# A change to a kernel

A Trainium2 kernel in raw Bass. Each change is traced through the code before it is run; then its result is given, and at the end why.

## The inputs

From the reference program:

~~~python
kernel_name = 'mk_gnn_ffn_d2_gnn_r16_6e0166'
~~~

The reference program's inputs, by name, type and shape:

~~~text
x: float32 [6250, 256]
src: int32 [100000]
dst: int32 [100000]
edge_attr_64: float32 [100000, 64]
edge_weight: float32 [100000]
L0_gnn_w_self: float32 [256, 256]
L0_gnn_w_neigh: float32 [256, 256]
L0_ffn_sW1: float32 [256, 256]
L0_ffn_sb1: float32 [256]
L0_ffn_sW2: float32 [256, 128]
L0_ffn_sb2: float32 [128]
L0_ffn_sW3: float32 [128, 256]
L0_ffn_sb3: float32 [256]
L0_ffn_eW1: float32 [4, 256, 128]
L0_ffn_eb1: float32 [4, 128]
L0_ffn_eW2: float32 [4, 128, 64]
L0_ffn_eb2: float32 [4, 64]
L0_ffn_eW3: float32 [4, 64, 256]
L0_ffn_eb3: float32 [4, 256]
L0_ffn_gW: float32 [256, 4]
L0_ffn_gb: float32 [4]
L1_gnn_u: float32 [64, 128]
L1_gnn_W1: float32 [448, 512]
L1_gnn_b1: float32 [512]
L1_gnn_W2: float32 [512, 256]
L1_gnn_b2: float32 [256]
L1_ffn_Wg: float32 [8, 256]
L1_ffn_bg: float32 [8]
L1_ffn_W1: float32 [8, 1024, 256]
L1_ffn_b1: float32 [8, 1024]
L1_ffn_W2: float32 [8, 256, 1024]
L1_ffn_b2: float32 [8, 256]
~~~

## The kernel

This version passes the check below. Parts that the changes do not touch are left out, as marked.

~~~python
import concourse.bass as bass
from concourse import mybir
from contextlib import ExitStack
import itertools
import math
P = 128
D = 256
N = 6250
NT = -(-N // P)
NP = NT * P
G = 7
NG = NT // G
E = 100000
RUN = 4
NC = -(-E // (P * RUN)) * RUN
EP = NC * P
PAD_KEY = NP
NB = NT + 1
RUNS = NC // RUN
SLOTS = 7
ITS = RUNS // SLOTS
assert ITS * SLOTS == RUNS
QC = 112
QJ = NC // QC
COL_PARTS = ((0, 4), (4, QJ))
IDX_PARTS = (0, 3, SLOTS)
HALF_B = 25
X_PARTS = ((0, 1), (1, 3), (3, NG))
assert QC * QJ == NC
STEP4 = 16
HALF4 = 4
NI4 = -(-(-(-E // (P * RUN)) + NT - 1) // STEP4) * STEP4
IJ = -(-NI4 // P)
AHEAD = 4
COUNT_ITS = 7
FIRST = 96
RANKS = 4
UNTIL = 200
# ... lines 39 to 44 stand in the diff
assert NRANK >= NT + 1
EA = 64
ER = EA + 2
RING = 8
assert NC + P <= 2 * 512
NX = 8
HX = 1024
W = 2 * P
NWIDE = -(-(2 * NP - NX * (W - 1)) // W)
NBLK = (2 * NP - NWIDE * W + NX * (P - 1)) // P
NBLK += NBLK % 2
NTAB = NWIDE + 2 + NBLK + 2
SPARE = NBLK + 2 - (2 * NP - NWIDE * W) // P
assert NWIDE % 2 == 0 and SPARE * P >= 2 * W and W == D
CAP = NP + P
ED = D + 1 + NX
assert NG % 2 == 1
# ... lines 62 to 68 left out
ds = bass.ds
class Chain:
    def __init__(self, engine, sem, base=0):
        self.engine, self.sem, self.base, self.n = engine, sem, base, 0
    def add(self, instruction):
        self.n += 1
        instruction.then_inc(self.sem, 1)
    def sync(self):
        self.engine.wait_ge(self.sem, self.base + self.n)
def wide(v, n):
    return v[:, :].unsqueeze(2).to_broadcast([P, G, n])
# ... lines 80 to 82 left out
assert sum(PAIRS, ()) == sum(FOURS, ()) == tuple(range(G))
XN_PARTS = (range(0, 4), range(4, G))
assert NB % 5 == 0
HALVES = ((0, 4 * P), (4 * P, G * P))
SC = 28
# ... lines 88 to 91 left out
QUARTERS = NC // SC // NG
assert QUARTERS == 4 and QUARTERS * SC * NG == NC and 4 * SC // EACH == 28
assert NC % (2 * SC) == 0 and SC % EACH == 0 and 2 * SC % (TURNS * EACH) == 0
H5_BASE, A5_BASE, T5_BASE = NG * 4, NG * 2, NG * 2
def build(nc, a, out):
    ctx = ExitStack()
    def sb(name, shape, dt=f32, scope=None):
        return (scope or ctx).enter_context(nc.sbuf_tensor(name, shape, dt))
    def sem(name):
        return ctx.enter_context(nc.semaphore(name))
    def dram(name, shape, dt=f32):
        return nc.dram_tensor(name, shape, dt, kind="Internal").ap()
    with ctx:
        xn_d = dram("xn_rows", [NP, D])
# ... lines 106 to 111 stand in the diff
        iota_r = sb("iota_r", [P, P])
        upper = sb("upper", [P, P])
        ones = sb("ones", [P, P])
        xr = sb("xr", [P, NT, D])
        rstd = sb("rstd", [P, NT])
        nmr = sb("nmr", [P, NT])
        sd = sb("sd", [P, G])
        eps = sb("eps", [P, 1])
        early = ctx.enter_context(ExitStack())
        pos_i = sb("pos_i", [P, NC], i32, early)
        acc = sb("acc", [P, NB, D], f32, early)
        s_const = sem("constants")
        s_x = [sem(f"x_loaded{g}") for g in range(len(X_PARTS))]
        s_dst = sem("dst_loaded")
# ... lines 126 to 146 left out
        def alone(engine):
            engine.sem_inc(s_turn, 1)
        def normalise(dve, own, x, g, ln, s_var, s_sd, s_rstd):
            nc.vector.memset(ln["nil"][:, 2:3], 0.0)
            for k in range(G):
                last = nc.vector.bn_stats(ln["stats"][:, k, :], x[:, ds(g * G + k, 1), :].squeeze(1))
# ... lines 153 to 165 left out
        def banks(first, width):
            return psum[:, first:first + -(-width // 512), :].rearrange("p b n -> p (b n)")[:, 0:width]
        def top_two(own, gt, g1, rev, n):
            for v, o, eq, sc, key, src in (("v1", "o1", "eq", "sc", "k1", "g"), ("v2", "o2", "eq2", "sc2", "k2", "g2")):
# ... lines 170 to 176 left out
                own.add(nc.vector.tensor_tensor(gt[sc][:, :, :], gt[eq][:, :, :], rev[:, 0:n].unsqueeze(1).to_broadcast([P, G, n]), ALU.mult))
# ... lines 178 to 189 left out
        with ExitStack() as ph:
            it_src = sb("it_src", [P, NC], i32, ph)
            dst_c = sb("dst_c", [P, NC], f32, ph)
            w_c = sb("w_c", [P, NC], f32, ph)
            rows = sb("rows", [P, SLOTS * RUN, D], f32, ph)
            shared = sb("shared", [P, 5 * QJ * P], f32, ph)
            hot = shared[:, 0:RING * RUN * P].rearrange("p (u c n) -> p u c n", u=RING, c=RUN)
            raw_f = shared[0:QC, 0:3 * QJ * P].rearrange("p (n j e) -> p n j e", n=3, j=QJ)
            raw_i = shared[0:QC, 3 * QJ * P:5 * QJ * P].bitcast(i32).rearrange("p (n j e) -> p n j e", n=2, j=QJ)
            idx = sb("idx", [P, SLOTS * RUN], i32, ph)
            tile_b0 = sb("tile_b0", [P, NI4 + AHEAD], f32, ph)
            row_i = sb("row_i", [1, 4, NI4 + AHEAD], i32, ph)
            row4_i = sb("row4_i", [1, 2, NI4 + P], i32, ph)
            iota_i = sb("iota_i", [P, P], i32, ph)
            dst_i = sb("dst_i", [P, NC], i32, ph)
            src_i = sb("src_i", [P, NC], i32, ph)
            dst_f = sb("dst_f", [P, NC], f32, ph)
            src_f = sb("src_f", [P, NC], f32, ph)
            junk = sb("junk", [P, NC], f32, ph)
            junk2 = sb("junk2", [P, NC], f32, ph)
# ... lines 210 to 225 left out
            ddif = sb("ddif", [P, NT], f32, ph)
            geq = sb("geq", [P, IJ, NT], f32, ph)
            prod = sb("prod", [P, IJ, NT], f32, ph)
# ... lines 229 to 239 left out
            kb = sb("kb", [P, NC], f32, ph)
            halves = [j[:, :].bitcast(bf16).rearrange("p (h c) -> p h c", h=2) for j in (junk, junk2)]
            kept = psum[:, RING - 2:RING, :].rearrange("p b n -> p (b n)")
            mask, iota_p = kept[:, 0:NC], kept[:, NC:NC + P]
            rank, pos = dst_f, sb("pos", [P, NC], f32, ph)
            def bank(u):
                return u if u < RING - 2 else u - AHEAD
            def evicted(u):
                return u + 1 + AHEAD if bank(u) in (RING - 2 - AHEAD, RING - 1 - AHEAD) else u + 1
# ... lines 249 to 257 left out
            with nc.Block() as block:
                @block.sync
                def _(sp):
# ... lines 261 to 268 left out
                    for g in range(NG):
                        for h, tiles in enumerate(XN_PARTS):
                            sp.wait_ge(s_xn, g * G + tiles[-1] + 1)
                            first = (g * G + tiles[0]) * P
                            sp.dma_start(xn_d[first:first + len(tiles) * P, :].rearrange("(t p) d -> p t d", p=P),
                                         xn_st[:, tiles[0]:tiles[-1] + 1, :]).then_inc(s_xst[h], 16)
                    sp.sem_inc(s_free0, SLOTS)
                    sp.wait_ge(s_row, 1)
                    with sp.Fori(0, ITS) as it:
                        for u in range(SLOTS):
                            done = sp.value_load(row_i[0:1, 3, ds(it * SLOTS + u, 1)], min_val=1, max_val=NI4 + RING)
                            sp.wait_ge(s_mm, done)
                            sp.sem_inc(s_free0, 1)
                    sp.wait_ge(s_row, 2)
                    sp.dma_start(item_d.unsqueeze(0), row4_i[:, :, :]).then_inc(s_rst, 16)
                    sp.wait_ge(s_rst, 16)
                @block.gpsimd
                def _(pool):
                    own = Chain(pool, s_const)
                    own.add(pool.memset(ident[:, :], 0.0))
                    own.add(pool.memset(ones[:, :], 1.0))
# ... lines 290 to 296 left out
                    own.add(pool.affine_select(out=ident[:, :], in_=ident[:, :], compare_op=ALU.not_equal,
                                               fill=1.0, base=0, pattern=[[-1, P]], channel_multiplier=1))
                    own.add(pool.affine_select(out=upper[:, :], in_=ones[:, :], compare_op=ALU.is_gt,
# ... lines 300 to 303 left out
                    with pool.Fori(0, ITS) as it:
                        for u in range(SLOTS):
# ... lines 306 to 310 left out
                            for c in range(u * RUN, (u + 1) * RUN):
# ... lines 312 to 315 left out
                def _(act):
                    act.wait_ge(s_own, 2)
                    act.wait_ge(s_const, 7)
                    act.dma_start(xd_d[NX * CAP:NX * CAP + SPARE * P, :].rearrange("(r p) d -> p r d", p=P),
                                  zero[:, :].unsqueeze(1).to_broadcast([P, SPARE, ED])).then_inc(s_xdz, 16)
# ... lines 321 to 324 left out
                    def normalised(g):
                        act.wait_ge(s_ln, g + 1)
                        for h, tiles in enumerate(XN_PARTS):
                            if g > 0:
                                act.wait_ge(s_xst[h], 16 * g)
                            for k in tiles:
# ... lines 331 to 339 left out
                    def indices(part, first):
                        c0, c1 = IDX_PARTS[part] * RUN, IDX_PARTS[part + 1] * RUN
                        nc.scalar.activation(idx[:, c0:c1], it_src[:, ds(first + c0, c1 - c0)], ACT.Copy).then_inc(s_idx, 1)
# ... lines 343 to 357 left out
                    def weigh(it, u):
                        act.wait_ge(s_const, 1)
                        act.wait_ge(s_gat[u], it * (16 * RUN) + 16 * RUN)
                        for c in range(RUN):
                            row = rows[:, u * RUN + c, :]
                            last = nc.scalar.activation(row, row, ACT.Copy, scale=w_c[:, ds((it * SLOTS + u) * RUN + c, 1)])
                        last.then_inc(s_got, 1)
                    with act.Fori(0, COUNT_ITS) as it:
                        for u in range(SLOTS):
                            weigh(it, u)
                            if u + 1 in IDX_PARTS:
                                indices(IDX_PARTS.index(u + 1) - 1, (it + 1) * (SLOTS * RUN))
                            source_count(it * SLOTS + u + 1)
                    with act.Fori(COUNT_ITS, ITS - 1) as it:
                        for u in range(SLOTS):
                            weigh(it, u)
                            if u + 1 in IDX_PARTS:
                                indices(IDX_PARTS.index(u + 1) - 1, (it + 1) * (SLOTS * RUN))
# ... lines 376 to 379 left out
                def _(dve):
                    own = Chain(dve, s_own)
                    dve.sem_inc(s_acc, RING)
# ... lines 383 to 392 left out
                    own.add(nc.vector.memset(row_i[:, :, NI4:NI4 + AHEAD], 1))
                    own.add(nc.vector.memset(row4_i[:, :, NI4:NI4 + P], 0))
                    own.add(nc.vector.memset(tile_b0[:, NI4:NI4 + AHEAD], 0.0))
# ... lines 396 to 401 left out
                    dve.sem_inc(s_sgn, 1)
                    def columns(n, to):
                        for h, (j0, j1) in enumerate(COL_PARTS):
                            dve.wait_ge(s_et, 2 * n + h + 1)
                            here = psum[:, 2 * n + h, 0:(j1 - j0) * QC]
                            if n == 0:
                                last = nc.vector.tensor_scalar(to[:, j0 * QC:j1 * QC], here, float(NP - 1), None, ALU.min)
                            else:
                                last = nc.vector.tensor_copy(to[:, j0 * QC:j1 * QC], here)
                            last.then_inc(s_ec, 1)
                    for g in range(NG):
# ... lines 413 to 422 left out
                        dve.sem_inc(s_var, 1)
# ... lines 424 to 442 left out
                    def item_tables(runs_per_item):
# ... lines 444 to 458 left out
                        own.add(nc.vector.tensor_tensor(geq[:, :, :], iend[:, 0:NT].unsqueeze(1).to_broadcast([P, IJ, NT]),
                                                        item_f[:, :].unsqueeze(2).to_broadcast([P, IJ, NT]), ALU.is_le))
# ... lines 461 to 464 left out
                        own.add(nc.vector.tensor_tensor(ddif[:, :], dif[:, 1:NB], dif[:, 0:NT], ALU.subtract))
                        own.sync()
                        own.add(nc.vector.tensor_tensor(prod[:, :, :], geq[:, :, :],
                                                        ddif[:, :].unsqueeze(1).to_broadcast([P, IJ, NT]), ALU.mult))
# ... lines 469 to 473 left out
                        own.add(nc.vector.tensor_scalar(tab[:, 1, :], tab[:, 1, :], float(RUNS - 1), None, ALU.min))
# ... lines 475 to 477 left out
                    own.add(nc.vector.tensor_scalar(upper_half, upper_half, float(NC), 0.5, ALU.add, ALU.mult))
                    own.sync()
                    dve.sem_inc(s_cum, 1)
# ... lines 481 to 483 left out
                    item_tables(P * RUN)
                    own.add(nc.vector.tensor_scalar(sev_i[:, :], tab[:, 1, :], 9363.0, None, ALU.mult))
                    own.add(nc.vector.tensor_tensor(upto[:, :, :], item_f[:, :].unsqueeze(2).to_broadcast([P, IJ, NB]),
                                                    c0_i[:, 0:NB].unsqueeze(1).to_broadcast([P, IJ, NB]), ALU.subtract))
# ... lines 488 to 492 left out
                    own.add(nc.vector.tensor_tensor(upto[:, :, :], upto[:, :, :], ni[:, :].unsqueeze(1).to_broadcast([P, IJ, NB]), ALU.min))
# ... lines 494 to 500 left out
                    dve.sem_inc(s_tab, 1)
# ... lines 502 to 506 left out
                    dve.sem_inc(s_row, 1)
# ... lines 508 to 512 left out
                    def table(row, at):
                        return nc.values_load_multi_w_load_instructions(
                            row_i[0:1, row, ds(at, AHEAD)], [mybir.EngineType.DVE], min_val=row, max_val=NB - 1 if row == 0 else RUNS,
                            skip_runtime_bounds_check_because="tiles and runs are clamped to the last")[1]
                    def onehots(i, u, run):
                        dve.wait_ge(s_mm, i + 1)
                        nc.vector.scalar_tensor_tensor(
                            hot[:, u, :, :], iota_p.unsqueeze(1).to_broadcast([P, RUN, P]), tile_b0[:, ds(i, 1)],
                            dst_c[:, ds((run - 1) * RUN, RUN)].unsqueeze(2).to_broadcast([P, RUN, P]), ALU.add, ALU.is_equal).then_inc(s_hot, 1)
                    def products(first, half):
                        tiles = table(0, first + half * AHEAD)
                        runs = table(1, first + half * AHEAD + AHEAD)
                        for k in range(AHEAD):
                            u = half * AHEAD + k
                            onehots(first + u + AHEAD, (u + AHEAD) % RING, runs[k])
                            dve.wait_ge(s_mm, first + u + RING + 1)
                            dve.wait_ge(s_acc, first + u + RING)
                            there = acc[:, ds(tiles[k], 1), :].squeeze(1)
                            nc.vector.tensor_tensor(there, there, psum[:, bank(u), 0:D], ALU.add).then_inc(s_acc, 1)
                    runs = table(1, 0)
# ... lines 533 to 537 left out
                    dve.wait_ge(s_acc, RING + FIRST)
# ... lines 539 to 543 left out
                    dve.sem_inc(s_cum, 1)
# ... lines 545 to 551 left out
                    dve.sem_inc(s_tab, 1)
# ... lines 553 to 555 left out
                    dve.sem_inc(s_row, 1)
                    dve.sem_inc(s_rank, 1)
# ... lines 558 to 580 left out
                def _(pe):
                    pe.sem_inc(s_mm, RING)
# ... lines 583 to 595 left out
                    nc.tensor.matmul(psum[:, 6, 0:NB + 1], ones[:, :], cum[:, 0, :], start=True, stop=True).then_inc(s_off, 1)
                    pe.wait_ge(s_ec, 6)
                    def in_rows(bank, kinds):
                        for n, k in enumerate(kinds):
                            for j in range(IJ):
                                at = (n * IJ + j) * P
# ... lines 602 to 609 left out
                    def products(it):
                        for half in range(2):
                            at = it * RING + half * AHEAD
                            slots = nc.values_load_multi_w_load_instructions(
                                row_i[0:1, 2, ds(at, AHEAD)], [mybir.EngineType.PE], min_val=0, max_val=(SLOTS - 1) * RUN,
                                skip_runtime_bounds_check_because="a slot is a run's number modulo SLOTS")[1]
                            for k in range(AHEAD):
                                u = half * AHEAD + k
                                pe.wait_ge(s_hot, it * RING + u + 1)
                                pe.wait_ge(s_acc, it * RING + evicted(u))
                                run = pe.value_load(row_i[0:1, 1, ds(at + k, 1)], min_val=1, max_val=RUNS)
                                pe.wait_ge(s_got, run)
                                for c in range(RUN):
                                    last = nc.tensor.matmul(psum[:, bank(u), 0:D], hot[:, u, c, :], rows[:, ds(slots[k] + c, 1), :].squeeze(1),
                                                            start=c == 0, stop=c == RUN - 1)
                                last.then_inc(s_mm, 1)
# ... lines 626 to 644 left out
        with ExitStack() as ph3:
# ... lines 646 to 710 left out
            with nc.Block() as block:
                @block.sync
                def _(sp):
# ... lines 714 to 716 left out
                    for dst, src in (
# ... lines 718 to 726 left out
                        (b3[4:5, :], a["sb3"].unsqueeze(0)),
                        (gw[:, :, :], a["gW"].rearrange("(c p) n -> p c n", p=P)),
                        (gb[:, :], a["gb"].unsqueeze(0)),
                        (b1[:, 0:2], a["sb1"].rearrange("(m p) -> p m", p=P)),
                        (b1[:, 2:6], a["eb1"].rearrange("e p -> p e")),
                        (b2[:, 0:1], a["sb2"].unsqueeze(1)),
# ... lines 733 to 738 left out
                    with sp.Fori(0, NC // SC // 2 - 1) as it:
# ... lines 740 to 744 left out
                def _(pool):
# ... lines 746 to 756 left out
                    def behind_dense(g, first, k):
                        if k in (0, 2) and not first:
# ... lines 759 to 780 left out
                    def scatter(g, first):
                        for q in range(QUARTERS):
# ... lines 783 to 785 left out
                            at = ds(g * (QUARTERS * SC) + q * SC, SC)
                            pool.tensor_copy(sidx[:, h, :], pos_i[:, at]).then_inc(s_side, 1)
                            pool.wait_ge(s_side, g * QUARTERS + q + 1)
                            alone(pool)
                            for c in range(SC):
                                batch = (q * SC + c) // EACH
                                turn = batch % TURNS
                                if c % EACH == 0:
                                    behind_dense(g, first, batch)
                                    if not (first and batch < TURNS):
                                        pool.wait_ge(s_sca[turn], (g * (QUARTERS // 2 * PER_TURN) + batch // TURNS) * (16 * EACH))
                                        alone(pool)
                                pool.indirect_dma_start(
                                    out=edges_d, out_offset=bass.IndirectOffsetOnAxis(ap=sidx[:, h, c:c + 1], axis=0),
                                    in_=stage[:, h, c, :], in_offset=None).then_inc(s_sca[turn], 16)
                    scatter(0, True)
                    with pool.Fori(1, NG) as g:
                        scatter(g, False)
                    for turn in range(TURNS):
                        pool.wait_ge(s_sca[turn], 16 * EACH * PER_TURN * (NC // SC // 2))
                @block.scalar
                def _(act):
                    act.wait_ge(s_w3, 16 * 18)
                    act.wait_ge(s_c3, 7)
                    act.sem_inc(s_t2, 1)
                    act.sem_inc(s_hx, 1)
                    with act.Fori(0, NG) as g:
                        act.wait_ge(s_const, 1)
                        act.wait_ge(s_t2, g * 2 + 1)
                        for j, ks in enumerate(PAIRS):
                            for k in ks:
                                t = g * G + k
                                nc.scalar.activation(xs[:, k, 0:D], xr[:, ds(t, 1), :].squeeze(1), ACT.Identity,
                                                     bias=nmr[:, ds(t, 1)], scale=rstd[:, ds(t, 1)])
                                last = nc.scalar.activation(xs[:, k, D:2 * D], acc[:, ds(t, 1), :].squeeze(1), ACT.Copy)
# ... lines 821 to 833 left out
                        for ks in FOURS:
                            for k in ks:
                                last = nc.scalar.activation(xs[:, k, 0:D], xr[:, ds(g * G + k, 1), :].squeeze(1), ACT.Identity,
# ... lines 837 to 853 left out
                        for ks in FOURS:
                            for k in ks:
                                last = nc.scalar.activation(xs[:, k, 0:D], xr[:, ds(g * G + k, 1), :].squeeze(1), ACT.Identity,
# ... lines 857 to 865 left out
                def _(pe):
                    pe.wait_ge(s_w3, 16 * 18)
                    pe.wait_ge(s_c3, 7)
                    pe.sem_inc(s_x2, 1)
                    pe.sem_inc(s_hc5, 1)
                    with pe.Fori(0, NG) as g:
                        def transposes(j):
# ... lines 873 to 875 left out
                            for k in PAIRS[j]:
                                for c in range(4):
                                    last = nc.tensor.transpose(psum[:, 4 + k % 4, c * P:(c + 1) * P], xs[:, k, c * P:(c + 1) * P], ident[:, :])
                            last.then_inc(s_t1, 1)
                        def products(j):
                            pe.wait_ge(s_t1c, g * 4 + j + 1)
                            for k in PAIRS[j]:
                                for c in range(4):
                                    w = (w_self if c < 2 else w_neigh)[:, c % 2, :]
                                    last = nc.tensor.matmul(psum[:, k // 2, k % 2 * D:(k % 2 + 1) * D], tT[:, k % 4, c, :], w,
                                                            start=c == 0, stop=c == 3)
                            last.then_inc(s_gnn, 1)
# ... lines 888 to 896 left out
                        products(0)
                        transposes(2)
                        products(1)
                        transposes(3)
                        products(2)
                        products(3)
                        for r, ks in enumerate(FOURS):
                            pe.wait_ge(s_y, g * 2 + r + 1)
                            for k in ks:
                                for c in range(2):
                                    at = k % 2 * D + c * P
                                    last = nc.tensor.transpose(psum[:, 4 + k // 2, at:at + P], xs[:, k, c * P:(c + 1) * P], ident[:, :])
# ... lines 909 to 914 left out
                        def logits(ks):
                            for k in ks:
# ... lines 917 to 919 left out
                                last = nc.tensor.matmul(psum[:, 0, k * 4:k * 4 + 4], ones[0:1, :], gb[:, :], start=False, stop=True)
# ... lines 921 to 940 left out
                        for n, (c0, c1) in enumerate(HALVES):
                            for k in range(c0 // P, c1 // P):
                                last = nc.tensor.transpose(psum[0:5, n, k * P - c0:(k + 1) * P - c0], cf[:, k, :], ident[:, :])
# ... lines 944 to 951 left out
                        for ks in FOURS:
                            for k in ks:
                                there = psum[:, 4 + k // 2, k % 2 * D:(k % 2 + 1) * D]
                                for m in range(3):
                                    nc.tensor.matmul(there, h2[:, m, k * P:(k + 1) * P], w3[:, m, :], start=m == 0, stop=False)
                                last = nc.tensor.matmul(there, cfT[:, k * P:(k + 1) * P], b3[:, :], start=False, stop=True)
                            last.then_inc(s_y3, 1)
                        for r, ks in enumerate(FOURS):
                            pe.wait_ge(s_a5, g * 2 + r + 1)
                            for k in ks:
                                for c in range(2):
                                    at = k % 2 * D + c * P
                                    last = nc.tensor.transpose(psum[:, k // 2, at:at + P], xs[:, k, c * P:(c + 1) * P], ident[:, :])
# ... lines 965 to 971 left out
                def _(dve):
                    dve.wait_ge(s_c3, 7)
                    nc.vector.tensor_copy(rev[:, :], rev_i[:, :]).then_inc(s_own3, 1)
                    with dve.Fori(0, NG) as g:
                        own = Chain(dve, s_own3, 1 + g * DENSE0_OWN)
                        def turned(bank, ks):
                            here = banks(bank + ks[0] // 2, len(ks) * D).rearrange("p (k c n) -> p c k n", c=2, n=P)
                            there = yT[:, :, ks[0] * P:(ks[-1] + 1) * P].rearrange("p c (k n) -> p c k n", n=P)
                            return nc.vector.tensor_copy(there, here)
# ... lines 981 to 992 left out
                        for k in range(G):
                            x = xr[:, ds(g * G + k, 1), :].squeeze(1)
# ... lines 995 to 1037 left out
                        assert own.n == DENSE0_OWN, own.n
# ... lines 1039 to 1048 left out
        s_free = sem("moe_dispatch_done")
        s_pad = sem("moe_filled")
        s_sum = sem("rows_stored_out")
        s_dp = [sem(f"moe_slot_moved{k}") for k in range(G)]
        with ExitStack() as ph4:
            sums = sb("sums", [P, NB, P], f32, ph4)
            aggT = sums[0:EA + 1, :, :]
            rcount = sb("rcount", [P, NB], f32, ph4)
            s_own4 = sem("later_vector_own")
            s_one = sem("l1_onehot_ready")
            s_prd = sem("l1_products")
            s_add = sem("l1_added")
            s_row4 = [sem(f"l1_rows_loaded{u}") for u in range(STEP4)]
            s_deg = sem("l1_degrees_in_psum")
            with ExitStack() as ph5:
                items4 = sb("items4", [2, NI4 + P], i32, ph5)
                tile_bi = sb("tile_bi", [P, NI4 + P], i32, ph5)
# ... lines 1066 to 1078 stand in the diff
                                    skip_runtime_bounds_check_because="a run's number is clamped to the last")[1]
                                for k in range(RING):
                                    u = half * RING + k
# ... lines 1082 to 1105 stand in the diff
                        own = Chain(dve, s_own4)
                        own.add(nc.vector.memset(aggT[:, :, :], 0.0))
                        dve.wait_ge(s_rst, 48)
                        own.add(nc.vector.tensor_scalar(tile_b[:, :], tile_bi[:, :], float(P), None, ALU.mult))
                        own.sync()
                        def onehots(it, u):
                            dve.wait_ge(s_row4[u], it * 16 + 16)
                            dve.wait_ge(s_prd, STEP4 - RING + it * STEP4 + u + 1)
                            nc.vector.scalar_tensor_tensor(
                                hot4[:, u % RING, :, :], iota_r[:, :].unsqueeze(1).to_broadcast([P, RUN, P]), tile_b[:, ds(it * STEP4 + u, 1)],
# ... lines 1116 to 1138 stand in the diff
                gw1e = sb("gw1e", [EA, 4, P], f32, ph6)
                u0 = sb("u0", [P, 1], f32, ph6)
                gb1 = sb("gb1", [P, 4], f32, ph6)
                hbias = sb("hbias", [P, 4], f32, ph6)
                gw2 = sb("gw2", [P, 4, D], f32, ph6)
                gb2 = sb("gb2", [P, D], f32, ph6)
                fg = sb("fg", [P, 2, NX], f32, ph6)
                fbg = sb("fbg", [P, NX], f32, ph6)
                rev5 = sb("rev5", [P, NX], f32, ph6)
                rev5_i = sb("rev5_i", [P, NX], i32, ph6)
                spread = sb("spread", [P, G, P], f32, ph6)
                xs6 = sb("xs6", [P, 3, G, ED], f32, ph6)
                token = sb("token", [P, NT], i32, ph6)
                hx5 = sb("hx5", [P, 4, G * P], f32, ph6)
# ... lines 1153 to 1169 left out
                def part(whole, first, *shape):
                    n = math.prod(shape)
                    names = "abc"[:len(shape)]
                    return whole[:, first:first + n].rearrange(f"p ({' '.join(names)}) -> p {' '.join(names)}",
# ... lines 1174 to 1183 left out
                pad_i, nb_i, nb_s = (part(flat, first, NX).bitcast(i32) for first in itertools.islice(after, 3))
# ... lines 1185 to 1220 left out
                NARROW = NWIDE + 2
                LAST = NX * CAP + (SPARE - 1) * P
# ... lines 1223 to 1238 left out
                with nc.Block() as block:
                    @block.sync
                    def _(sp):
                        with nc.allow_non_contiguous_dma(reason="a few hundred biases"):
                            for dst, src in (
                                (gw1e[:, :, :], a["g_W1"][D:D + EA, :].rearrange("p (m n) -> p m n", n=P)),
                                (gw1u, a["g_W1"][D + EA:D + EA + P, :].rearrange("p (m n) -> p m n", n=P)),
                                (u0[:, :], a["g_u"][0, :].unsqueeze(1)),
# ... lines 1247 to 1256 left out
                        with nc.allow_non_contiguous_dma(reason="the experts' biases by hidden unit"):
# ... lines 1258 to 1263 left out
                        sp.wait_ge(s_x3, NT)
                        sp.dma_start(out["y"][(NT - G) * P:NP, :].rearrange("(t p) d -> p t d", p=P), xr[:, NT - G:NT, :]).then_inc(s_sum, 16)
# ... lines 1266 to 1268 left out
                        sp.wait_ge(s_y6, NT)
                        sp.wait_ge(s_tab, 3)
                        def expert(j):
                            return sp.value_load(etab[0:1, ds(j, 1)], min_val=0, max_val=NX - 1)
                        def weights_of(e, u, signal):
                            sp.dma_start(wide_w[:, u, :, :], a["f_W1"][ds(e, 1), :, :].squeeze(0).rearrange("(c p) n -> p c n", p=P)).then_inc(signal, 16)
                        def load_wide(j, u):
                            first = sp.value_load(rtab[0:1, ds(j, 1)], min_val=0, max_val=LAST - P)
                            sp.dma_start(wide_x[:, u, :, :], xd_d[ds(first, W), :].rearrange("(p h) d -> p h d", h=2)).then_inc(s_in[u], 16)
                        for u in range(2):
                            weights_of(expert(u), u, s_in[u])
                        sp.wait_ge(s_free, NG)
                        for u in range(2):
                            load_wide(u, u)
                        with sp.Fori(0, NWIDE // 2 - 1) as it:
# ... lines 1284 to 1290 left out
                        def load_narrow(j, u):
                            first = sp.value_load(rtab[0:1, ds(j + NARROW, 1)], min_val=0, max_val=LAST)
                            sp.dma_start(xb[:, u, :], xd_d[ds(first, P), :]).then_inc(s_in[u], 16)
                        for u in range(2):
                            sp.wait_ge(s_in[u], 16 * NWIDE)
                            sp.sem_inc(s_in[u], 32)
# ... lines 1297 to 1300 left out
                        with sp.Fori(0, NBLK // 2) as it:
# ... lines 1302 to 1313 left out
                    def _(pool):
                        pool.iota(rev5_i[:, :], pattern=[[-1, NX]], base=NX, channel_multiplier=0).then_inc(s_c5, 1)
                        pool.iota(run_i[:, :], pattern=[[CAP, NX]], base=-1, channel_multiplier=0).then_inc(s_c5, 1)
                        pool.iota(token[:, :], pattern=[[P, NT]], base=0, channel_multiplier=1).then_inc(s_c5, 1)
# ... lines 1318 to 1320 left out
                        def bias(g):
                            x = xr[:, ds(g * G, G), :]
                            pool.tensor_tensor(x, x, gb2[:, :].unsqueeze(1).to_broadcast([P, G, D]), ALU.add).then_inc(s_c5, 1)
                        pool.wait_ge(s_w3, 16 * (18 + 8))
                        for g in range(NG):
                            bias(g)
                        def dispatch(g):
                            pool.wait_ge(s_pl7, g + 1)
                            for k in range(G):
                                for n in range(2):
                                    pool.indirect_dma_start(
                                        out=xd_d, out_offset=bass.IndirectOffsetOnAxis(ap=id6[:, g % 3, n, k:k + 1], axis=0),
                                        in_=xs6[:, g % 3, k, :], in_offset=None).then_inc(s_dp[k], 16)
                        def dispatched(g):
                            for k in range(G):
                                pool.wait_ge(s_dp[k], g * 32 + 32)
# ... lines 1337 to 1343 stand in the diff
                        pool.wait_ge(s_n7, NG + 2)
                        pool.wait_ge(s_pl7, NG + 1)
# ... lines 1346 to 1352 stand in the diff
                            alone(pool)
                            pool.tensor_copy(wide_meta[:, u, :, :], wide_early[:, u, :, :]).then_inc(s_meta, 1)
                        wide_tokens(0, 0)
                        with pool.Fori(0, NWIDE // 2) as it:
                            for u in range(2):
                                j = it * 2 + u
                                wide_tokens(j + 1, 1 - u)
                                for h in range(2):
                                    pool.wait_ge(s_yw, j * 2 + h + 1)
                                    alone(pool)
                                    pool.indirect_dma_start(
                                        out=out["y"], out_offset=bass.IndirectOffsetOnAxis(ap=wide_meta[:, u, h, 0:1].bitcast(i32), axis=0),
                                        in_=wide_y[:, u, h, :], in_offset=None, compute_op=ALU.add).then_inc(s_yo, 16)
                                pool.wait_ge(s_yo, (j + 1) * 32)
# ... lines 1367 to 1372 left out
                        with pool.Fori(0, NBLK // 2) as it:
# ... lines 1374 to 1383 left out
                    def _(act):
# ... lines 1385 to 1388 left out
                        def node_rows(g):
                            for k in range(G):
                                t = g * G + k
                                last = nc.scalar.activation(spread[:, k, :], ident[:, :], ACT.Copy, scale=rcount[:, ds(t, 1)])
# ... lines 1393 to 1399 left out
                        def gate_rows(g):
                            act.wait_ge(s_ln6, g + 1)
                            if g >= 3:
                                act.wait_ge(s_free, g - 2)
                            for k in range(G):
                                nc.scalar.activation(xs6[:, g % 3, k, 0:D], xr[:, ds(g * G + k, 1), :].squeeze(1), ACT.Identity,
# ... lines 1406 to 1438 left out
                        act.sem_inc(s_yb, 1)
                        with act.Fori(0, NWIDE // 2) as it:
                            for u in range(2):
                                j = it * 2 + u
                                e = act.value_load(etab[0:1, ds(j, 1)], min_val=0, max_val=NX - 1)
# ... lines 1444 to 1459 left out
                        with act.Fori(0, NBLK // 2) as it:
                            for u in range(2):
                                j = it * 2 + u
                                e = act.value_load(etab[0:1, ds(j + NARROW, 1)], min_val=0, max_val=NX - 1)
# ... lines 1464 to 1476 left out
                    def _(pe):
# ... lines 1478 to 1481 left out
                        def reciprocals(g):
                            pe.wait_ge(s_a5, A5_BASE + g + 1)
                            for n, (c0, c1) in enumerate(HALVES):
                                nc.tensor.matmul(psum[0:EA, n, 0:c1 - c0], ones[:, 0:EA], spread[:, c0 // P:c1 // P, :].rearrange("p k n -> p (k n)"),
                                                 start=True, stop=True).then_inc(s_t5, 1)
                        def hidden(g):
                            pe.wait_ge(s_tc5, T5_BASE + g * 2 + 2)
                            pe.wait_ge(s_x3, g * G)
                            for q in range(8):
# ... lines 1491 to 1493 left out
                                mean = aggT[0:EA, ds(g * G + c0 // P, (c1 - c0) // P), :].rearrange("p k n -> p (k n)")
                                nc.tensor.matmul(psum[:, 4 + q % 4, 0:c1 - c0], gw1e[:, m, :], mean, start=True, stop=True).then_inc(s_h5, 1)
                        def counts(g):
                            pe.wait_ge(s_n7, g + 1)
                            nc.tensor.matmul(psum[:, 3, 0:NX], ones[:, :], cnt6[:, :], start=True, stop=True)
# ... lines 1499 to 1509 left out
                        def turn(g, k):
# ... lines 1511 to 1513 left out
                            for c in range(2):
                                last = nc.tensor.transpose(psum[:, k % 2, c * P:(c + 1) * P], xs6[:, g % 3, k, c * P:(c + 1) * P], ident[:, :])
# ... lines 1516 to 1555 left out
                        def expert(j):
                            return pe.value_load(etab[0:1, ds(j, 1)], min_val=0, max_val=NX - 1)
                        def wide_transpose(j, u, n):
# ... lines 1559 to 1561 left out
                            for c in range(2):
                                for h in range(2):
                                    last = nc.tensor.transpose(psum[:, 0, c * W + h * P:c * W + (h + 1) * P],
                                                               wide_x[:, u, h, c * P:(c + 1) * P], ident[:, :])
# ... lines 1566 to 1568 left out
                        with pe.Fori(0, NWIDE // 2) as it:
                            for u in range(2):
# ... lines 1571 to 1580 left out
                                for h in range(2):
                                    for m in range(M):
# ... lines 1583 to 1586 left out
                                        last = nc.tensor.matmul(psum[:, 5 + h, 0:D], wide_hT[:, m, h * P:(h + 1) * P],
                                                                fw2[:, ds(e, 1), m, :].squeeze(1), start=m == 0, stop=m == M - 1)
                                    last.then_inc(s_m2, 1)
                        def transpose_x(j, u, n):
                            pe.wait_ge(s_in[u], n + LOADED)
                            pe.wait_ge(s_xc, j + TURNED)
                            for c in range(2):
                                last = nc.tensor.transpose(psum[:, 0, c * P:(c + 1) * P], xb[:, u, c * P:(c + 1) * P], ident[:, :])
# ... lines 1595 to 1606 left out
                        with pe.Fori(0, NBLK // 2) as it:
                            for u in range(2):
# ... lines 1609 to 1611 left out
                                for m in range(M):
                                    last = nc.tensor.transpose(psum[:, 3 + m // 4, m % 4 * P:(m % 4 + 1) * P], hs[:, m * P:(m + 1) * P], ident[:, :])
# ... lines 1614 to 1621 left out
                                for m in range(M):
                                    last = nc.tensor.matmul(psum[:, 5, 0:D], hT[:, m, :], fw2[:, ds(now, 1), m, :].squeeze(1), start=m == 0, stop=m == M - 1)
                                last.then_inc(s_m2, 1)
                    @block.vector
                    def _(dve):
# ... lines 1627 to 1633 left out
                        def node_columns(g):
                            for n, (c0, c1) in enumerate(HALVES):
                                dve.wait_ge(s_t5, T5_BASE + g * 2 + n + 1)
                                mean = aggT[0:EA, ds(g * G + c0 // P, (c1 - c0) // P), :]
                                nc.vector.tensor_tensor(mean, mean, psum[0:EA, n, 0:c1 - c0].rearrange("p (k n) -> p k n", n=P), ALU.mult).then_inc(s_tc5, 1)
# ... lines 1639 to 1644 left out
                        def statistics(g, k):
                            dve.wait_ge(s_x3, g * G + k + 1)
                            last = nc.vector.bn_stats(ln6["stats"][:, k, :], xr[:, ds(g * G + k, 1), :].squeeze(1))
                            if k == G - 1:
                                own.add(last)
                        def node_sums(g, ks):
                            dve.wait_ge(s_c5, g + 7)
                            for k in ks:
                                dve.wait_ge(s_o5, g * G + k + 1)
                                x = xr[:, ds(g * G + k, 1), :].squeeze(1)
# ... lines 1655 to 1669 left out
                        def gates(g):
                            dve.wait_ge(s_lg6, g + 1)
                            nc.vector.tensor_tensor(gt5["g"][:, :, :], psum[:, 2, 0:NX * G].rearrange("p (k e) -> p k e", e=NX),
                                                    fbg[:, :].unsqueeze(1).to_broadcast([P, G, NX]), ALU.add).then_inc(s_gl6, 1)
# ... lines 1674 to 1685 left out
                        def places(g):
# ... lines 1687 to 1693 left out
                            for n, of in enumerate(("o1", "o2")):
                                own.add(nc.vector.tensor_tensor(sel6[:, n, :, :], gt5[of][:, :, :], pos6[:, :, :], ALU.mult))
# ... lines 1696 to 1722 left out
                        own = Chain(dve, s_own4, 4)
# ... lines 1724 to 1778 left out
                        dve.sem_inc(s_tab, 1)
# ... lines 1780 to 1815 left out
                        with dve.Fori(0, NBLK // 2) as it:
                            for u in range(2):
# ... lines 1818 to 1828 left out
                                nc.vector.tensor_tensor(yb[:, u, :], psum[:, 5, 0:D], fb2[:, ds(e, 1), :].squeeze(1), ALU.add).then_inc(s_yb, 1)
# ... lines 1830 to 1864 left out
~~~

## The check

Each version is built for the chip and then run in the instruction-level simulator with its race detector on. The run must end, and the outputs must be finite and agree with the reference within bounds. A version can fail by a data race, a semaphore race, a deadlock, NaN or inf, wrong values, a read of memory that it has not written, or a refusal by the build. The simulator fills memory that was never written with NaN and refuses most reads of bytes that still belong to an earlier tile. The race detector takes semaphore waits and drains, with what follows from them, as order. Queue order serves between TensorE's matmuls and transposes, except in the row-tile case below; on another engine it does not order a compute instruction's write after an earlier compute instruction's read, whatever the distance. It also counts as data races, when nothing orders them, two engines on one PSUM bank and 32-partition quadrant, reads included; two matmuls from different row tiles of one tiling mode into one bank and quadrant; and two Pool instructions in which different Q7 cores both read or both write the same 16 partitions, the cores being counted from each operand's start partition. A wait on an engine's compute instruction covers its earlier compute instructions. Most reads of SBUF or PSUM bytes last written under another tensor's name are refused, padding included.

## Change 1, to the kernel above

~~~diff
--- before.py
+++ after.py
@@ -39,6 +39,8 @@
 NI_A = 248
 assert NI_A % 8 == 0 and FIRST % 8 == 0 and UNTIL % 8 == 0
 assert RUNS + NT - 1 <= NI_A <= NI4
+ITS4 = (RUNS + NT - 1) // STEP4
+assert ITS4 * STEP4 + HALF4 == RUNS + NT - 1
 assert COUNT_ITS * SLOTS + 1 == NT + 1
 assert COUNT_ITS * SLOTS + NT + 1 - SLOTS <= FIRST
 NRANK = RANKS * (UNTIL - FIRST) // 8
@@ -106,6 +108,7 @@
         edges_d = dram("sorted_edges", [EP, ER])
         item_d = dram("item_rows", [2, NI4 + P], i32)
         xd_d = dram("dispatched", [NX * CAP + SPARE * P, ED])
+        degrees_d = dram("degrees_moved", [NB, P])
         hx_d = dram("hidden_parts", [NG * P, 4 * G * P])
         psum = ctx.enter_context(nc.psum_tensor("psum", [P, 8, 512], f32))
         ident = sb("ident", [P, P])
@@ -1066,13 +1069,15 @@
                 tile_b = sb("tile_b", [P, NI4 + P], f32, ph5)
                 rows4 = sb("rows4", [P, STEP4, RUN, ER], f32, ph5)
                 hot4 = sb("hot4", [P, RING, RUN, P], f32, ph5)
+                degrees = sb("degrees", [NB, P], f32, ph5)
+                s_deg_in = sem("l1_degrees_moved")
                 with nc.Block() as block:
                     @block.sync
                     def _(sp):
                         sp.dma_start(tile_bi[:, :], item_d[0:1, :].partition_broadcast(P).squeeze(1)).then_inc(s_rst, 16)
                         sp.dma_start(items4[:, :], item_d).then_inc(s_rst, 16)
                         sp.wait_ge(s_rst, 48)
-                        with sp.Fori(0, NI4 // STEP4) as it:
+                        with sp.Fori(0, ITS4) as it:
                             for half in range(2):
                                 runs = nc.values_load_multi_w_load_instructions(
                                     items4[1:2, ds(it * STEP4 + half * RING, RING)], [mybir.EngineType.SP], min_val=0, max_val=NC // RUN - 1,
@@ -1082,24 +1087,35 @@
                                     sp.wait_ge(s_prd, it * STEP4 + u + 1)
                                     sp.dma_start(rows4[:, u, :, :], edges_d[ds(runs[k] * (P * RUN), P * RUN), :].rearrange(
                                         "(p c) f -> p c f", c=RUN)).then_inc(s_row4[u], 16)
+                        runs = nc.values_load_multi_w_load_instructions(
+                            items4[1:2, ITS4 * STEP4:ITS4 * STEP4 + HALF4], [mybir.EngineType.SP], min_val=0, max_val=NC // RUN - 1,
+                            skip_runtime_bounds_check_because="a run's number is clamped to the last")[1]
                         for u in range(HALF4):
-                            sp.wait_ge(s_prd, NI4 + u + 1)
-                            sp.dma_start(rows4[:, u, :, :], edges_d[EP - P * RUN:EP, :].rearrange("(p c) f -> p c f", c=RUN)).then_inc(s_row4[u], 16)
+                            sp.wait_ge(s_prd, ITS4 * STEP4 + u + 1)
+                            sp.dma_start(rows4[:, u, :, :], edges_d[ds(runs[u] * (P * RUN), P * RUN), :].rearrange(
+                                "(p c) f -> p c f", c=RUN)).then_inc(s_row4[u], 16)
+                        sp.wait_ge(s_add, RING + ITS4 * STEP4 + HALF4)
+                        sp.dma_start(degrees_d.unsqueeze(0), aggT[EA:EA + 1, :, :]).then_inc(s_deg_in, 16)
+                        sp.wait_ge(s_deg_in, 16)
+                        sp.dma_start(degrees[:, :], degrees_d).then_inc(s_deg_in, 16)
+                        sp.wait_ge(s_deg_in, 32)
                     @block.tensor
                     def _(pe):
                         pe.sem_inc(s_prd, STEP4)
-                        with pe.Fori(0, NI4 // STEP4) as it:
+                        def products(it, u):
+                            pe.wait_ge(s_one, it * STEP4 + u + 1)
+                            pe.wait_ge(s_add, it * STEP4 + u + 1)
+                            for c in range(RUN):
+                                last = nc.tensor.matmul(psum[0:EA + 1, u % RING, 0:P], rows4[:, u, c, 0:EA + 1], hot4[:, u % RING, c, :],
+                                                        start=c == 0, stop=c == RUN - 1)
+                            last.then_inc(s_prd, 1)
+                        with pe.Fori(0, ITS4) as it:
                             for u in range(STEP4):
-                                pe.wait_ge(s_one, it * STEP4 + u + 1)
-                                pe.wait_ge(s_add, it * STEP4 + u + 1)
-                                for c in range(RUN):
-                                    last = nc.tensor.matmul(psum[0:EA + 1, u % RING, 0:P], rows4[:, u, c, 0:EA + 1], hot4[:, u % RING, c, :],
-                                                            start=c == 0, stop=c == RUN - 1)
-                                last.then_inc(s_prd, 1)
-                        pe.wait_ge(s_add, RING + NI4)
-                        for b in range(NB):
-                            last = nc.tensor.matmul(psum[:, 0, b:b + 1], aggT[EA:EA + 1, b, :], ones[EA:EA + 1, 0:1], start=True, stop=True)
-                        last.then_inc(s_deg, 1)
+                                products(it, u)
+                        for u in range(HALF4):
+                            products(ITS4, u)
+                        pe.wait_ge(s_deg_in, 32)
+                        nc.tensor.transpose(psum[:, HALF4, 0:NB], degrees[:, :], ident[0:NB, 0:NB]).then_inc(s_deg, 1)
                     @block.vector
                     def _(dve):
                         dve.sem_inc(s_add, RING)
@@ -1116,23 +1132,30 @@
                                 rows4[:, u, :, EA + 1:EA + 2].bitcast(i32).to_broadcast([P, RUN, P]), ALU.add, ALU.is_equal).then_inc(s_one, 1)
                         for u in range(HALF4):
                             onehots(0, u)
-                        with dve.Fori(0, NI4 // STEP4) as it:
+                        def add(it, u, tile):
+                            dve.wait_ge(s_prd, STEP4 + it * STEP4 + u + 1)
+                            dve.wait_ge(s_add, RING + it * STEP4 + u)
+                            there = aggT[:, ds(tile, 1), :].squeeze(1)
+                            nc.vector.tensor_tensor(there, there, psum[0:EA + 1, u % RING, 0:P], ALU.add).then_inc(s_add, 1)
+                        def tiles_of(first):
+                            return nc.values_load_multi_w_load_instructions(
+                                items4[0:1, ds(first, HALF4)], [mybir.EngineType.DVE], min_val=0, max_val=NB - 1,
+                                skip_runtime_bounds_check_because="a tile's number is a count of at most NB - 1 buckets")[1]
+                        with dve.Fori(0, ITS4) as it:
                             for quarter in range(4):
-                                tiles = nc.values_load_multi_w_load_instructions(
-                                    items4[0:1, ds(it * STEP4 + quarter * HALF4, HALF4)], [mybir.EngineType.DVE], min_val=0, max_val=NB - 1,
-                                    skip_runtime_bounds_check_because="a tile's number is a count of at most NB - 1 buckets")[1]
+                                tiles = tiles_of(it * STEP4 + quarter * HALF4)
                                 for k in range(HALF4):
                                     u = quarter * HALF4 + k
                                     if quarter < 3:
                                         onehots(it, u + HALF4)
                                     else:
                                         onehots(it + 1, k)
-                                    dve.wait_ge(s_prd, STEP4 + it * STEP4 + u + 1)
-                                    dve.wait_ge(s_add, RING + it * STEP4 + u)
-                                    there = aggT[:, ds(tiles[k], 1), :].squeeze(1)
-                                    nc.vector.tensor_tensor(there, there, psum[0:EA + 1, u % RING, 0:P], ALU.add).then_inc(s_add, 1)
+                                    add(it, u, tiles[k])
+                        tiles = tiles_of(ITS4 * STEP4)
+                        for u in range(HALF4):
+                            add(ITS4, u, tiles[u])
                         dve.wait_ge(s_deg, 1)
-                        nc.vector.tensor_scalar(rcount[:, :], psum[:, 0, 0:NB], 1.0, None, ALU.max).then_inc(s_own4, 1)
+                        nc.vector.tensor_scalar(rcount[:, :], psum[:, HALF4, 0:NB], 1.0, None, ALU.max).then_inc(s_own4, 1)
                         dve.wait_ge(s_own4, own.n + 1)
                         nc.vector.reciprocal(rcount[:, :], rcount[:, :]).then_inc(s_own4, 1)
             with ExitStack() as ph6:
@@ -1337,7 +1360,8 @@
                             pool.sem_inc(s_free, 1)
                         for g in range(NG - 1):
                             dispatch(g)
-                            dispatched(g)
+                            if g < NG - 3:
+                                dispatched(g)
                         dispatch(NG - 1)
                         pool.iota(zero8[:, D:D + 1].bitcast(i32), pattern=[[0, 1]], base=NP, channel_multiplier=1).then_inc(s_c5, 1)
                         pool.wait_ge(s_c5, NG + 7)
@@ -1346,7 +1370,9 @@
                         for e in range(NX):
                             pool.indirect_dma_start(out=xd_d, out_offset=bass.IndirectOffsetOnAxis(ap=pad_i[:, e:e + 1], axis=0),
                                                     in_=zero8, in_offset=None).then_inc(s_pad, 16)
-                        dispatched(NG - 1)
+                        for k in range(G):
+                            pool.wait_ge(s_dp[k], NG * 32)
+                        pool.sem_inc(s_free, 3)
                         pool.wait_ge(s_sum, 16 * NG)
                         def wide_tokens(j, u):
                             pool.wait_ge(s_xc, j + 1)
~~~

### Trace

**Step 1, inventory.**
- Hunk 1 adds `ITS4` and an assert.
- Hunk 2 adds DRAM `degrees_d [NB, P]`.
- Hunk 3 adds SBUF `degrees [NB, P]` and `s_deg_in`. The SP loop becomes `ITS4` trips, its four-item tail now loads real runs, and two DMAs move the degree row through DRAM. The PE loop becomes `ITS4` trips plus four products, and one transpose into bank 4 replaces NB matmuls into bank 0.
- Hunk 4 gives DVE `add` and `tiles_of`, a four-item tail, and a read of bank 4.
- Hunk 5 drops the Pool waits `dispatched(4)` and `dispatched(5)`.
- Hunk 6 replaces `dispatched(NG - 1)` by waits at `NG * 32` and `sem_inc(s_free, 3)`.

**Step 2, constants.** NT = 49, NB = 50 and NP = 6272. ceil(100000/512) = 196, so NC = 784 and RUNS = 196. RUNS + NT - 1 = 244, ITS4 = 15, and 15·16 + 4 = 244, so the assert holds. NI4 = 256.

**Step 3, do 244 items hold every real edge?** The sorted edges fill 196 runs. Each of the 48 boundaries between the 49 real tiles can split a run once, giving at most 196 + 48 = 244 pairs. The 352 pad edges have key NP, sort last, and belong to tile 49, which holds no real node. A 245th pair would therefore be a pad pair. Dropped items 244..255 cannot carry a real edge under this count. The table's inner lines are left out, but the assert `RUNS + NT - 1 <= NI_A` uses the same bound. `aggT` is zeroed by `memset`, so an unvisited tile is defined.

**Step 4, SP loads.** Item i waits `s_prd >= i + 1`, and `s_prd` starts at 16, so that means product i - 16 is done. Item 0 passes at once. Item 112 (trip 7) waits 113, so product 96 is done. Tail item 240 waits 241, so product 224 is done, and that product was the last reader of `rows4[:, 0]`. The one-hot that also read it comes before that product through `s_one`. Slot 0 receives 15 loop loads and one tail load, so `s_row4[0]` reaches 256.

**Step 5, DVE one-hots.** Four come before the loop. Trip 14, quarter 3 calls `onehots(15, k)`, which waits `s_row4[k] >= 256`, exactly the tail load. It also waits `s_prd >= 8 + 240 + k + 1 = 249 + k`, meaning product 232 + k, the last reader of `hot4` slot k. Total one-hots: 4 + 240 = 244. Does this cycle? DVE at item 236 needs the load of 240, the load needs product 224, and product 224 needs add 216, which is earlier in DVE order. It does not.

**Step 6, PE tail and adds.** `products(15, u)` waits `s_one >= 241 + u`; 244 will arrive. It waits `s_add >= 241 + u`, which with the initial 8 means add 232 + u, the last reader of bank u. `add(15, u, ...)` waits `s_prd >= 257 + u`, the product of item 240 + u, and `s_add >= 248 + u`, the preceding add. `tiles_of(240)` reads columns 240..243 of `items4`, loaded before `s_rst` reaches 48. Final `s_add` is 8 + 244 = 252, and SP waits `RING + 240 + 4` = 252. The counts close.

**Step 7, the degree row.** `aggT[EA:EA + 1, :, :]` is `[1, 50, 128]` on partition 64, and `degrees_d.unsqueeze(0)` has the same shape. SP issues the copy after all adds and waits 16 before reading `degrees_d` back. The Trainium skill's DMA page says two DMAs on a queue are not ordered and that the full semaphore count is what orders them; `sp.wait_ge(s_deg_in, 16)` supplies it. PE waits 32, which only both copies can give. All 50 × 128 elements of `degrees` are written under its own name before the read.

**Step 8, the transpose.** The input is `[50, 128]`, the identity `ident[0:50, 0:50]`, and the output `[128, 50]` fp32, 200 bytes in one bank. The input, from partition 0, is in SBUF and the output in PSUM. Element (p, b) becomes `aggT[EA, b, p]`, the layout the removed matmuls gave. The Trainium skill's PSUM page warns of engines meeting on one bank and quadrant. Bank 4 was last used by item 236, whose add precedes `s_add` 252 and so `s_deg_in` 32. Row tiles: earlier K = 128 products into bank 4 are complete by the same chain, so no concurrent row tile exists. DVE reads after `s_deg`. No missing order appears. `degrees` costs 512 bytes per partition, a small growth.

**Step 9, removed dispatch waits.** `dispatched(0..3)` each end in `s_free + 1`, so `s_free` stands at 4 when batches 4, 5 and 6 go out. ACT `gate_rows(g)` waits `g - 2`: values 1, 2, 3, 4 for g = 3..6. Batch 6 needs 4, which exists. Slots: batch 4 uses 1, batch 5 uses 2, and batch 6 uses 0, freed by batch 3. So `xs6` and `id6` show no printed overwrite of an unsent slot.

**Step 10, does something want 5 or 6 before the end?** The old code had 6 at `pool.wait_ge(s_pl7, NG + 1)`; now 4. A hidden wait for 5 or 6 on the way to that signal would deadlock. Printed waits are only `g - 2` and `NG`; the SP wait for `NG` comes before wide loads, and 4 + 3 = 7 satisfies it. The rest of `places` and the makers of `flat` and `zero8` are left out, so any aliasing of them with `xs6` cannot be decided here.

**Step 11, counts and DRAM overlap.** Each `s_dp[k]` gets 7·2·16 = 224 = `NG * 32`. `dispatched(3)` waits 128 before batch 4 is issued, so no later increment can meet it. The final wait is the total and is unambiguous. Pad scatters now overlap batches 4 and 5 as well as 6. By `CAP` regions, pad rows should start where an expert's count ends, and token rows hold distinct positions; the lines computing both are partly left out. SP reads `xd_d` for wide blocks only after `s_free` 7, and Pool waits all seven `s_dp` first.

**Step 12, forecast.** No printed line yields a fault. The riskiest new access is the transpose's read of `degrees` after the DRAM hop, closed by `pe.wait_ge(s_deg_in, 32)`. The residual doubt is a hidden `s_free` wait or an alias of an `xs6` slot. A pass is expected.

Verdict before the run: it passes the check (chance of passing: 83 in 100).

### Result

The version passed the check.

## Why change 1 passed

A near version failed with a semaphore race:

~~~text
SemaphoreRace: Pool (I-7061) waits for semaphore $194 moe_slot_moved0 >= 160, which can be met by Pool (I-6903) (incremented it to 144), Pool (I-6906) (incremented it to 160) and also by Pool (I-6989) (incremented it to 208), Pool (I-6992) (incremented it to 224): on hardware the wait may pass after either.
~~~

From that version to this one:

~~~diff
--- before.py
+++ after.py
@@ -1371,6 +1371,7 @@
                             pool.indirect_dma_start(out=xd_d, out_offset=bass.IndirectOffsetOnAxis(ap=pad_i[:, e:e + 1], axis=0),
                                                     in_=zero8, in_offset=None).then_inc(s_pad, 16)
-                        for g in range(NG - 3, NG):
-                            dispatched(g)
+                        for k in range(G):
+                            pool.wait_ge(s_dp[k], NG * 32)
+                        pool.sem_inc(s_free, 3)
                         pool.wait_ge(s_sum, 16 * NG)
                         def wide_tokens(j, u):
~~~

The easiest place to break is the end of Pool's dispatch. With `if g < NG - 3: dispatched(g)`, batches 4, 5 and 6 are issued with no completion wait between them. Each batch adds 32 to `s_dp[k]`, so batch 4 takes it to 160, batch 5 to 192 and batch 6 to 224.

The near version then called `dispatched(g)` for g = 4, 5, 6. Its first wait, `moe_slot_moved0 >= 160`, came after all six increments were already in flight. The message says that 144 and 160, or also 208 and 224, can meet it. The last two belong to batch 6. The rule behind the message is that an increment which a wait does not count must be ordered after the wait or after the increments that the wait counts; otherwise it races. The Trainium skill's DMA page agrees: DMAs in flight on one semaphore complete in no fixed order, so an intermediate count does not say which has landed.

After batch 6 this version waits only for `NG * 32` = 224 on each `s_dp[k]`. That is the sum of all 14 scatters of 16, so every increment is needed. `pool.sem_inc(s_free, 3)` replaces the three single increments, giving 4 + 3 = 7 for `sp.wait_ge(s_free, NG)`.

The earlier waits stay sound because `dispatched(3)` demands 128, the full count then issued, before `dispatch(4)` starts.

The trace in hindsight. The forecast was right. Step 11 decided it: 7·2·16 = 224 is the total, and 128 is waited for before batch 4 is issued. Step 12 ranked the transpose's read of `degrees` as riskiest; the near run points to the `s_dp` waits instead.

Step 1 miscounts the hunks. "Hunk 4 gives DVE `add`" is the fifth; "Hunk 5 drops the Pool waits" is the sixth; "Hunk 6" is the seventh, since SP and PE code spans the third and fourth.

Step 3 leaned on unprinted table lines, and steps 10 and 11 on unprinted aliases and pad places. The pass settles, for this simulator run, that none of these caused a failure; the chip was not run.

To carry over. When per-batch DMA waits are postponed until several batches sharing a semaphore are in flight, check that the wait is for the full total issued, or that every increment it does not count is ordered after the wait or after the increments it counts.
